# A change to a kernel

A Trainium2 kernel in raw Bass. Each change is traced through the code before it is run; then its result is given, and at the end why.

## The inputs

From the reference program:

~~~python
kernel_name = 'mk_xattn_ffn_d4_seqx_r8_a59b2f'
~~~

The reference program's inputs, by name, type and shape:

~~~text
x: float32 [32, 128, 128]
ctx_1024: float32 [32, 128, 128]
L0_xattn_Wg: float32 [128, 8]
L0_xattn_bg: float32 [8]
L0_xattn_W1: float32 [8, 128, 512]
L0_xattn_b1: float32 [8, 512]
L0_xattn_W2: float32 [8, 512, 128]
L0_xattn_b2: float32 [8, 128]
L0_ffn_centroids: float32 [8, 128]
L0_ffn_routing_bias: float32 [8]
L0_ffn_Wfc_r: float32 [8, 512, 128]
L0_ffn_Wproj_r: float32 [8, 128, 512]
L0_ffn_Wfc_sh: float32 [2, 512, 128]
L0_ffn_Wproj_sh: float32 [2, 128, 512]
L1_xattn_Wq: float32 [128, 128]
L1_xattn_bq: float32 [128]
L1_xattn_Wk: float32 [128, 128]
L1_xattn_bk: float32 [128]
L1_xattn_Wv: float32 [128, 128]
L1_xattn_bv: float32 [128]
L1_xattn_Wo: float32 [128, 128]
L1_xattn_bo: float32 [128]
L1_ffn_gate_w: float32 [8, 128]
L1_ffn_fc1_w: float32 [8, 512, 128]
L1_ffn_fc1_b: float32 [8, 1, 512]
L1_ffn_fc2_w: float32 [8, 512, 128]
L1_ffn_fc2_b: float32 [8, 1, 128]
L2_xattn_w_concat: float32 [128, 128]
L2_ffn_weight: float32 [128, 128]
L2_ffn_bias: float32 [128]
L3_xattn_Wq: float32 [16, 128, 8]
L3_xattn_Wk: float32 [16, 128, 8]
L3_xattn_Wv: float32 [16, 128, 8]
L3_xattn_Wo: float32 [128, 128]
L3_ffn_router_w: float32 [32, 128]
L3_ffn_router_bias: float32 [32]
L3_ffn_gate_w: float32 [32, 128, 128]
L3_ffn_up_w: float32 [32, 128, 128]
L3_ffn_down_w: float32 [32, 128, 128]
L3_ffn_sgate_w: float32 [512, 128]
L3_ffn_sup_w: float32 [512, 128]
L3_ffn_sdown_w: float32 [128, 512]
~~~

## The kernel

This version passes the check below. Parts that the changes do not touch are left out, as marked.

~~~python
from contextlib import ExitStack
import numpy as np
import concourse.bass as bass
from concourse import mybir
F32 = mybir.dt.float32
F32R = mybir.dt.float32r
BF16 = mybir.dt.bfloat16
F16 = mybir.dt.float16
FP8 = mybir.dt.float8e4
U32 = mybir.dt.uint32
I32 = mybir.dt.int32
ALU = mybir.AluOpType
ACT = mybir.ActivationFunctionType
AX = mybir.AxisListType
D = 128
TILES = 32
N = TILES * D
CH = 512
# ... lines 19 to 24 left out
HEADS = 16
# ... lines 26 to 34 left out
class Counter:
    def __init__(self, sem, base, per, slots):
        self.sem, self.base, self.per, self.slots = sem, base, per, slots
        self.credit = per * slots
    def done(self, i):
        return i * self.per + (self.base + self.per * (1 + self.slots))
    def free(self, i):
        return i * self.per + (self.base + self.per)
class Chain:
    def __init__(self, sem):
        self.sem, self.count = sem, 0
    def __call__(self, eng, instruction):
        self.count += 1
        instruction.then_inc(self.sem, 1)
        eng.wait_ge(self.sem, self.count)
class Core:
    def __init__(self, nc, ctx):
        self.nc, self.ctx, self.counters, self.chains, self.idle = nc, ctx, {}, {}, {}
        self.passed = ctx.enter_context(nc.semaphore("s_passed"))
    def sb(self, name, shape, dt=F32, ctx=None):
        return (ctx or self.ctx).enter_context(self.nc.sbuf_tensor(name, shape, dt))
    def ps(self, name, ctx, shape=(128, CH), dt=F32):
        return ctx.enter_context(self.nc.psum_tensor(name, list(shape), dt))
    def counter(self, name, items, per=1, slots=2):
        if name not in self.counters:
            made = sum(n not in SOFTWARE for n in (*self.counters, *self.idle))
            if name not in self.idle and (name in SOFTWARE or made < SEMAPHORES):
                self.idle[name] = [self.ctx.enter_context(self.nc.semaphore(f"s_{name}")), 0]
            old = name if name in self.idle else next(n for n in self.idle if n not in SOFTWARE)
            self.counters[name] = self.idle.pop(old)
        sem, base = self.counters[name]
        self.counters[name][1] += (items + slots) * per
        return Counter(sem, base, per, slots)
    def rest(self, *kept):
        for name in [n for n in self.counters if n not in kept]:
            self.idle[name] = self.counters.pop(name)
    def chain(self, name):
        if name not in self.chains:
            self.chains[name] = Chain(self.ctx.enter_context(self.nc.semaphore(f"s_{name}")))
# ... lines 74 to 82 left out
def front_phase(k, x, ctxT, router_w, router_b, turned_bias):
    nc = k.nc
    E, TOP2, SIZE, BLOCKS = 8, 2, PAIR_SIZE, PAIR_BLOCKS
    TPB = SIZE // D
    with ExitStack() as here:
# ... lines 88 to 102 left out
        high = k.counter("high", CHUNKS, slots=0)
# ... lines 104 to 120 left out
        def _(sp):
# ... lines 122 to 136 left out
            for by_column, by_row in turned_bias:
                sp.dma_start(by_row.rearrange("(e d) -> e d", d=D), by_column.rearrange("d e -> e d"),
                             allow_slow_non_contiguous=True).then_inc(k.b2_turned.sem, 16)
# ... lines 140 to 165 left out
        def _(act):
            nc.scalar.preload_act_table_set("sqrt_and_others")
            act.wait_ge(eps_ready.sem, eps_ready.done(0))
            for first, n in FRONT:
                chunks = range(first // TPC, (first + n) // TPC)
                for c in chunks:
                    part = cols(c, TPC)
                    act.wait_ge(merged.sem, merged.done(c))
                    act.activation(std[:, part], agg[:, part, 1], ACT.Sqrt, bias=k.eps[:]).then_inc(rooted.sem, 1)
                for c in chunks:
                    act.wait_ge(placed.sem, placed.done(c))
                    for i in range(c * TPC, c * TPC + TPC):
                        done = act.activation(k.rows[:, i, :D], k.X[:, cols(i, D)], ACT.Identity,
                                              bias=shift[:, i:i + 1], scale=rstd[:, i:i + 1])
                    done.then_inc(normed.sem, 1)
                for c in chunks:
                    act.activation(k.context[:, cols(c, TPC), 0, :], stage[:, c].rearrange("p (t q) -> p t q", q=D),
                                   ACT.Copy).then_inc(high.sem, 1)
# ... lines 184 to 186 left out
        def _(pe):
            pe.wait_ge(loaded.sem, loaded.done(1))
            pe.wait_ge(pair.ready.sem, pair.ready.done(0))
            def score(g):
# ... lines 191 to 194 left out
                if g >= 2:
                    pe.wait_ge(pair.kept.sem, pair.kept.done(g - 2))
                for t in range(n):
                    c, at = divmod(first + t, TPC)
# ... lines 199 to 208 left out
        def _(dve):
# ... lines 210 to 229 left out
            for g, (first, n) in enumerate(FRONT):
                chunks = range(first // TPC, (first + n) // TPC)
                dve.wait_ge(scored.sem, scored.done(g))
                dve.tensor_tensor(pair.by_tile(pair.scored[:, :n * E]), pair.by_tile(ps[g % 2][:, :n * E]),
                                  pair.every_tile(br[:], n), ALU.add).then_inc(pair.kept.sem, 1)
# ... lines 235 to 243 left out
            for c in range(CHUNKS):
                dve.wait_ge(high.sem, high.done(c))
# ... lines 246 to 250 left out
PAIR_BLOCKS = 39
FRONT_SENDS = 48
FRONT = ((0, 4), (4, 4), (8, 8), (16, 8), (24, 8))
# ... lines 254 to 256 left out
def send_pair(k, pool, m, sem):
    first, count = next((f, n) for f, n in FRONT if m < 2 * (f + n))
    j, t = divmod(m - 2 * first, count)
    i = first + t
    pool.indirect_dma_start(k.in_rows[:], bass.IndirectOffsetOnAxis(ap=k.sent_to[:, j, i:i + 1], axis=0),
                            k.rows[:, i], None).then_inc(sem, 16)
class PairChoice:
    HALF_UP = PAIR_SIZE / 2 - 0.5
    WHOLE = 1.5 * 2.0 ** 31
    def __init__(self, k, name, ctx):
        E = 8
        self.k, self.E = k, E
        self.scored = k.sb(f"{name}_scored", [128, WIDEST * E], F32, ctx)
        self.rev = k.sb(f"{name}_rev", [128, E], F32, ctx)
        self.ones, self.ahead = (k.sb(f"{name}_{w}", [128, D], BF16, ctx) for w in ("ones", "ahead"))
        self.starts = k.sb(f"{name}_starts", [128, 1], F32, ctx)
        self.chain_mask = {n: k.sb(f"{name}_chain_mask{n}", [128, E, n + 1], F32, ctx) for n in {n for _, n in FRONT}}
        self.best8 = k.sb(f"{name}_best8", [128, WIDEST, 8], F32, ctx)
        self.which8 = k.sb(f"{name}_which8", [128, WIDEST, 8], U32, ctx)
        self.picks = k.sb(f"{name}_picks", [128, 2, 2, WIDEST * E], BF16, ctx)
        self.counts, self.filled = (k.sb(f"{name}_{w}", [128, E * (WIDEST + 1)], F32, ctx) for w in ("counts", "filled"))
        self.whole, self.step_on, self.kept_end, self.held_end, self.begun, self.ended, self.next_row = \
            (k.sb(f"{name}_{w}", [128, E], F32, ctx)
             for w in ("whole", "step_on", "kept_end", "held_end", "begun", "ended", "next_row"))
        self.more, self.upto = (k.sb(f"{name}_{w}", [128, E + 1], F32, ctx) for w in ("more", "upto"))
        self.row, self.beyond = (k.sb(f"{name}_{w}", [128, WIDEST * E], F32, ctx) for w in ("row", "beyond"))
        self.products = k.sb(f"{name}_products", [128, 2, WIDEST * E], F32, ctx)
        self.at = k.sb(f"{name}_at", [128, 2, WIDEST], F32, ctx)
        self.tab = k.sb(f"{name}_tab", [128, 2], F32, ctx)
        self.diag = k.sb(f"{name}_diag", [128, 2, 128], F32, ctx)
        self.full = k.sb(f"{name}_full", [128, 128], F32, ctx)
        self.limit = k.sb(f"{name}_limit", [128, PAIR_BLOCKS], F32, ctx)
        self.ready = k.counter("rev_ready", 1, slots=0)
        self.kept = k.counter("kept", len(FRONT), slots=0)
        self.picked = k.counter("picked", len(FRONT), slots=0)
        self.shifted = k.counter("gates_shifted", len(FRONT), slots=0)
        self.ranked = k.counter("ranked", len(FRONT), slots=0)
        self.placed = k.counter("rows_placed", len(FRONT), slots=0)
        self.tabled = k.counter("tabled", 1, slots=0)
        self.table_out = k.counter("table_spread", 1, slots=0)
# ... lines 297 to 303 left out
        E = self.E
# ... lines 305 to 317 left out
        for mask, at in ((self.ahead, 0), (self.ones, WIDEST * self.E)):
# ... lines 319 to 331 left out
    def pick(self, dve, link, g):
        k, E = self.k, self.E
        first, n = FRONT[g]
        tiles = bass.ds(first, n)
        dve.wait_ge(self.kept.sem, self.kept.done(g))
# ... lines 337 to 347 left out
        dve.tensor_tensor(k.gates[:, :2, tiles].rearrange("p j t -> p t j"), self.best8[:, :n, :2],
                          self.best8[:, :n, 0:1].to_broadcast([128, n, 2]), ALU.subtract).then_inc(self.shifted.sem, 1)
    def place(self, dve, link, g, ps):
        k, E = self.k, self.E
        first, n = FRONT[g]
# ... lines 353 to 374 left out
        dve.tensor_copy(k.sent_to[:, :2, bass.ds(first, n)], self.at[:, :, :n]).then_inc(self.placed.sem, 1)
    def advance(self, dve, link, g):
        E, more, upto, n = self.E, self.more, self.upto, FRONT[g][1]
        after = FRONT[min(g + 1, len(FRONT) - 1)][1]
# ... lines 379 to 384 left out
    def table(self, dve, link, ps):
        k, tpb = self.k, PAIR_SIZE // D
        blocks = PAIR_BLOCKS
# ... lines 388 to 398 left out
        link(dve, dve.tensor_scalar(k.expert_of[:, :blocks], ps[:, :blocks], float(self.E - 1), None, ALU.min))
        link(dve, dve.tensor_copy(self.limit[:], ps[:, 128:128 + blocks]))
        link(dve, dve.tensor_tensor(k.used[:, :blocks * tpb].rearrange("p (b t) -> p b t", t=tpb),
                                    k.slot[:, :tpb].unsqueeze(1).to_broadcast([128, blocks, tpb]),
                                    spread(self.limit[:], tpb), ALU.is_lt))
    def weigh(self, dve, link, red):
        gates = self.k.gates[:, :2]
        link(dve, dve.tensor_reduce(red[:], gates.rearrange("p j t -> p t j"), AX.X, ALU.add))
        link(dve, dve.tensor_scalar(red[:], red[:], 1e-12, None, ALU.max))
        link(dve, dve.reciprocal(red[:], red[:]))
# ... lines 409 to 415 stand in the diff
        got = k.sb(f"{name}_got", [128, SLOTS, TPC, routed * D], F32, here) if routed else None
        bst = k.sb(f"{name}_bst", [128, TILES, 6], F32, here)
        agg = k.sb(f"{name}_agg", [128, TILES, 2], F32, here)
        std, rstd, shift = (k.sb(f"{name}_{w}", [128, TILES], F32, here) for w in ("std", "rstd", "shift"))
        ring = None if rows else k.sb(f"{name}_xn", [128, 4, TPC, D], F32, here)
        xs = k.sb(f"{name}_xs", [128, 2, CH], F32, here) if router else None
        psb = [k.ps(f"{name}_psb{u}", here) for u in range(4)]
        psl = [k.ps(f"{name}_psl{u}", here) for u in range(2)]
        brought = [k.counter(f"brought{u}", CHUNKS // SLOTS, 16, slots=0) if routed else None for u in range(SLOTS)]
        weighed = k.counter("row_weighed", CHUNKS * (TPC + 1) * bool(routed), slots=0)
# ... lines 426 to 434 left out
        high = k.counter("high", CHUNKS * columns, slots=0)
        low = k.counter("low", CHUNKS * columns, slots=0)
        scored = k.counter("scored", CHUNKS * bool(router), slots=0)
        kept = k.counter("kept", CHUNKS * bool(router), slots=0)
        n_loads = 0
        if router:
            wr_dram, br_dram, E, logits = router
# ... lines 442 to 445 left out
        def normal(c, t):
            if rows:
                return k.rows[:, c * TPC + t, :D]
            return ring[:, c % 4, t]
        if n_loads or routed:
            @block.sync
            def _(sp):
                if router:
                    sp.dma_start(wr[:], wr_dram).then_inc(loaded.sem, 16)
                if routed:
                    for c in range(CHUNKS):
# ... lines 457 to 462 stand in the diff
        def _(act):
            nc.scalar.preload_act_table_set("sqrt_and_others")
            def root(c):
                part = cols(c, TPC)
                act.wait_ge(merged.sem, merged.done(c))
                act.activation(std[:, part], agg[:, part, 1], ACT.Sqrt, bias=k.eps[:]).then_inc(rooted.sem, 1)
            def scale(c):
                act.wait_ge(placed.sem, placed.done(c))
                if c >= 4 and not rows:
# ... lines 472 to 477 left out
            def take(c):
                act.wait_ge(turned.sem, turned.done(c))
                if router:
                    if c >= 2:
                        act.wait_ge(scored.sem, scored.done(c - 2))
                        if columns:
                            act.wait_ge(low.sem, low.done(c - 2))
                    act.activation(xs[:, c % 2], psb[c % 4][:], ACT.Copy).then_inc(taken.sem, 1)
                if columns:
                    act.activation(k.xn[:, 0, cols(c)], psb[c % 4][:], ACT.Copy).then_inc(high.sem, 1)
# ... lines 488 to 505 left out
        def _(pe):
            if n_loads:
                pe.wait_ge(loaded.sem, loaded.done(n_loads - 1))
            def turn(c):
# ... lines 510 to 512 left out
                if c >= 4 and columns:
                    pe.wait_ge(high.sem, high.done(c - 4))
                    if not router:
                        pe.wait_ge(low.sem, low.done(c - 4))
# ... lines 517 to 519 left out
            def product(c):
                pe.wait_ge(taken.sem, taken.done(c))
                if c >= 2:
                    pe.wait_ge(kept.sem, kept.done(c - 2))
# ... lines 524 to 541 left out
        def _(dve):
# ... lines 543 to 572 left out
            def split(c):
                if columns:
                    dve.wait_ge(high.sem, high.done(c))
# ... lines 576 to 579 left out
                    dve.tensor_tensor(k.xn[:, 1, cols(c)], source, k.xn[:, 0, cols(c)].bitcast(F32), ALU.subtract) \
                        .then_inc(low.sem, 1)
                if router:
                    dve.wait_ge(scored.sem, scored.done(c))
                    dve.tensor_copy(logits[:, cols(c, TPC * E)], psl[c % 2][:, :TPC * E]).then_inc(kept.sem, 1)
# ... lines 585 to 603 left out
CUT = 63
OUT_ROWS = TOP * N + 95 * 256
EARLY = 6
def send_rows(k, pool, m, sem):
# ... lines 608 to 614 stand in the diff
    PARTS = N // size
    sort = E > 8
    tpb = size // D
    with ExitStack() as here:
# ... lines 619 to 627 left out
        before = k.sb(f"{name}_before", [128, 128], BF16, here)
# ... lines 629 to 645 left out
        at = k.sb(f"{name}_at", [128, top, TILES], F32, here)
# ... lines 647 to 671 left out
        if bias is not None:
            @block.sync
            def _(sp):
                sp.nop().then_inc(loaded.sem, loaded.credit)
                sp.dma_start(br[:], bias.partition_broadcast(128)).then_inc(loaded.sem, 16)
                sp.wait_ge(loaded.sem, loaded.done(0))
        @block.gpsimd
        def _(pool):
# ... lines 680 to 688 left out
            const(pool, pool.iota(k.rows[:, :, D:D + top], [[top * D, TILES], [1, top]], base=0,
                                  channel_multiplier=top, allow_small_or_imprecise_dtypes=True))
            const(pool, pool.iota(k.ids[:, :blocks * tpb], [[D, blocks * tpb]], base=top * N, channel_multiplier=1))
            const(pool, pool.memset(chain_mask[:], 1.0))
            const(pool, pool.memset(chain_mask[:].rearrange("p (e l) -> p e l", l=L)[:, :, 0:1], 0.0))
            if cap is not None:
                const(pool, pool.iota(first_row[:], [[cap, E]], base=0, channel_multiplier=0,
                                      allow_small_or_imprecise_dtypes=True))
# ... lines 697 to 708 stand in the diff
                act.activation(work[:], eq[:], ACT.Sigmoid).then_inc(curved.sem, 1)
                act.wait_ge(shifted.sem, shifted.done(1))
                act.activation(tops[:], tops[:], ACT.Exp).then_inc(curved.sem, 1)
            elif rule == "logits" or sort:
# ... lines 713 to 734 left out
        def _(dve):
# ... lines 736 to 744 left out
            elif rule == "softmax" and not sort:
                link(dve, dve.tensor_reduce(red[:], v3(logits[:]), AX.X, ALU.max))
                dve.tensor_tensor(v3(eq[:]), v3(logits[:]), spread(red[:], E), ALU.subtract).then_inc(shifted.sem, 1)
# ... lines 748 to 785 left out
            def weights():
# ... lines 787 to 791 left out
                if rule != "softmax" or sort:
                    last = rule == "sigmoid"
                    link(dve, dve.tensor_reduce(red[:], tops[:].rearrange("p j t -> p t j"), AX.X, ALU.max))
                    dve.tensor_tensor(tops[:], tops[:], red[:].unsqueeze(1).to_broadcast([128, top, TILES]),
                                      ALU.subtract).then_inc(shifted.sem, 1)
# ... lines 797 to 862 left out
            link(dve, dve.scalar_tensor_tensor(tab[:, 1:2], here_b, -float(size), tab[:, 1:2], ALU.mult, ALU.add))
# ... lines 864 to 866 left out
            link(dve, dve.tensor_copy(k.expert_at[:, :blocks], ps_tab[:, :blocks]))
            link(dve, dve.tensor_scalar(k.expert_of[:, :blocks], ps_tab[:, :blocks], float(E - 1), None, ALU.min))
            link(dve, dve.tensor_copy(limit[:, :blocks], ps_tab[:, 128:128 + blocks]))
            link(dve, dve.tensor_tensor(k.used[:, :blocks * tpb].rearrange("p (b t) -> p b t", t=tpb),
# ... lines 871 to 877 stand in the diff
    UP = FT * D
    HB = 2 * CH
    B = 256
    TPB = B // D
    func = {"relu": ACT.Relu, "gelu": ACT.Gelu}[kind]
    steps = CHUNKS * shared
    many = max(fixed, 1)
    loads = blocks // many
    RAW = 5
    ROWS_IN = 6
    OUT = 4
    with ExitStack() as here:
        raw = k.sb(f"{name}_raw", [128, RAW, WC], F32, here)
        xr = k.select[:, :2 * ROWS_IN * TPB * DW].bitcast(F32).rearrange("p (s t d) -> p s t d", s=ROWS_IN, d=DW)
# ... lines 892 to 895 left out
        b1 = k.sb(f"{name}_b1", [128, RAW, FT], F32, here) if bias else None
        b2 = k.sb(f"{name}_b2", [128, RAW, D], F32, here) if bias else None
        psu = [k.ps(f"{name}_psu{u}", here, (128, HB)) for u in range(2)]
# ... lines 899 to 913 stand in the diff
            second = k.counter("second_product", steps)
            evac = k.counter("y_evacuated", CHUNKS)
            zturned = k.counter("y_turned", CHUNKS)
            zout = k.counter("y_kept", CHUNKS, slots=1)
        per = 16 * (3 if bias else 1)
        sent = k.counter("rows_sent", TILES * top - early, 16, slots=0)
        zeroed = k.counter("zeroed", int(clear_last), slots=0)
        w_in = [k.counter(f"w_in{v}", -(-(loads - v) // RAW), per, slots=0) for v in range(RAW)]
        x_in = [k.counter(f"x_in{v}", -(-(blocks - v) // ROWS_IN), 16, slots=0) for v in range(ROWS_IN)]
        y_out = [k.counter(f"y_out{v}", -(-(blocks - v) // OUT), 16 * TPB, slots=0) for v in range(OUT)]
# ... lines 924 to 926 left out
        kept = k.counter("x_kept", blocks, slots=0)
# ... lines 928 to 935 left out
        def _(sp):
            if bias:
                sp.wait_ge(k.b2_turned.sem, k.b2_turned.done(1))
            def fetch_weights(n):
                v = n % RAW
                if n >= RAW:
# ... lines 942 to 949 stand in the diff
                    sp.dma_start(b1[:, v], bias[0][:, bass.ds(e * FT, FT)]).then_inc(w_in[v].sem, 16)
                    sp.dma_start(b2[:, v], bias[1][bass.ds(e * D, D)].partition_broadcast(128)) \
                        .then_inc(w_in[v].sem, 16)
            def fetch_rows(b):
                v = b % ROWS_IN
                if b >= ROWS_IN:
                    sp.wait_ge(turned.sem, turned.done(b - ROWS_IN))
# ... lines 957 to 965 stand in the diff
            for b in range(ROWS_IN):
                fetch_rows(b)
            for b in range(blocks):
                if b + ROWS_IN < blocks:
# ... lines 970 to 973 left out
                if clear_last and b < LAST_BLANKS:
# ... lines 975 to 981 left out
        def _(pool):
# ... lines 983 to 991 left out
            for v in range(OUT):
                pool.wait_ge(y_out[v].sem, y_out[v].done((blocks - 1 - v) // OUT))
        @block.tensor
        def _(pe):
            def shared_up(t):
                n, c = t % shared, t // shared
                xh, xl = (k.xn[:, part, c * CH:c * CH + CH] for part in range(2))
                pe.wait_ge(low.sem, low.done(n))
# ... lines 1000 to 1035 left out
            def turn(b):
                pe.wait_ge(x_in[b % ROWS_IN].sem, x_in[b % ROWS_IN].done(b // ROWS_IN))
                if b > 0:
                    pe.wait_ge(kept.sem, kept.done(b - 1))
# ... lines 1040 to 1042 left out
            def up(b):
                n = load_of(b)
                pe.wait_ge(w_in[n % RAW].sem, w_in[n % RAW].done(n // RAW))
                pe.wait_ge(kept.sem, kept.done(b))
# ... lines 1047 to 1077 left out
        def _(act):
            def shared_curve(t):
                for p in range(2):
# ... lines 1081 to 1083 left out
                    for dst in (hf[:, p], hh[:, t % 2, p * HB:p * HB + HB]):
                        for f in range(2):
                            half = slice(f * CH, f * CH + CH)
                            last = act.activation(dst[:, half], psu[p][:, half], func)
# ... lines 1088 to 1096 stand in the diff
            for b in range(blocks):
                v = load_of(b) % RAW
                if b >= 2:
                    act.wait_ge(b_second.sem, b_second.done(b - 2))
                for p in range(2):
                    act.wait_ge(b_first.sem, b_first.done(2 * b + p))
                    if bias:
# ... lines 1104 to 1111 left out
        def _(dve):
            def split_h(t):
                for p in range(2):
                    part = slice(p * HB, p * HB + HB)
                    dve.wait_ge(acted.sem, acted.done(2 * t + p))
                    dve.tensor_tensor(hl[:, t % 2, part], hf[:, p], hh[:, t % 2, part].bitcast(F32), ALU.subtract) \
# ... lines 1118 to 1121 left out
                dve.tensor_copy(ys[:, o % 2], psy[o % 2][:]).then_inc(evac.sem, 1)
            def add_shared(o):
                dve.wait_ge(zturned.sem, zturned.done(o))
                dve.tensor_tensor(k.X[:, cols(o)], k.X[:, cols(o)], psz[:], ALU.add).then_inc(zout.sem, 1)
# ... lines 1126 to 1134 stand in the diff
                    if new:
                        evacuate(t // shared - 1)
                    if t + 1 < steps:
                        split_h(t + 1)
# ... lines 1139 to 1142 left out
            def keep_x(b):
# ... lines 1144 to 1146 left out
                dve.tensor_copy(xt[:, b % 2], pst[:, :B]).then_inc(kept.sem, 1)
# ... lines 1148 to 1177 left out
def gated_phase(k, name, E, top, w_dram, shared, choice, out):
    nc = k.nc
    WC = 3 * D
# ... lines 1181 to 1183 left out
    NP = NT // 2
# ... lines 1185 to 1190 left out
    with ExitStack() as here:
        wres = k.arena[:, :E * WC]
        weights_end = k.sb(f"{name}_experts_end", [128, E * WC - 2 * N], F32, here)
        wh = k.sb(f"{name}_wh", [128, shared, WC], F32R, here)
        wl = k.sb(f"{name}_wl", [128, shared, WC], F32R, here)
# ... lines 1196 to 1199 left out
        raw = k.sb(f"{name}_raw", [128, WC], F32, here)
# ... lines 1201 to 1224 left out
        first = k.counter("first_product", steps)
# ... lines 1226 to 1236 left out
        kept = k.counter("x_kept", 2 * NP, slots=0)
# ... lines 1238 to 1259 left out
        def _(sp):
            def fetch(q):
                if q % NP == 0:
                    for place in range(4):
                        sp.wait_ge(choice.sent[place].sem, choice.sent[place].done((q // NP + 1) * TPC * top - 1))
                if q >= XIN:
                    sp.wait_ge(turned.sem, turned.done(q - XIN))
                sp.dma_start(xr[:, q % XIN], k.last_rows[q * UP:(q + 1) * UP].rearrange("(t p) d -> p t d", p=D)) \
                    .then_inc(x_in[q % XIN].sem, 16)
            for q in range(XIN):
                fetch(q)
            for q in range(2 * NP):
                if q + XIN < 2 * NP:
                    fetch(q + XIN)
                if 24 <= q < 24 + 5 * shared and q % 5 == 4:
# ... lines 1275 to 1277 left out
                    sp.dma_start(raw[:], w_dram[:, (E + n) * WC:(E + n + 1) * WC]).then_inc(w_in.sem, 16)
# ... lines 1279 to 1286 left out
        def _(pool):
            for m in range(HROWS):
                if m == 8:
                    last_norm.normalise(pool, CHUNKS - 1)
                if m >= 8:
                    pool.wait_ge(kept.sem, kept.done((m - 8) * 3 // 4))
# ... lines 1293 to 1307 left out
        def _(pe):
# ... lines 1309 to 1350 left out
            def one(p, stage):
                tiles = (2 * p, 2 * p + 1)
                if stage == "turn":
                    pe.wait_ge(x_in[p % XIN].sem, x_in[p % XIN].done(p // XIN))
                    if p >= 1:
                        pe.wait_ge(kept.sem, kept.done(p - 1))
# ... lines 1357 to 1359 left out
                elif stage == "first":
                    pe.wait_ge(kept.sem, kept.done(p))
# ... lines 1362 to 1411 left out
        def _(act):
            for s in (gated, hhigh):
                act.nop().then_inc(s.sem, s.credit)
            def split_columns(c):
                act.activation(k.xn[:, 0, cols(c)], k.columns[:, 1, cols(c)], ACT.Copy).then_inc(xhigh.sem, 1)
# ... lines 1417 to 1420 left out
            def high(t):
                act.wait_ge(hidden.sem, hidden.done(t))
                act.wait_ge(second.sem, second.free(t))
                act.activation(hh[:, t % 4], hf[:, t % 2], ACT.Copy).then_inc(hhigh.sem, 1)
# ... lines 1425 to 1434 left out
            def one(p, stage):
                if stage == "turn":
# ... lines 1437 to 1439 left out
                    act.activation(xt[:, p % 2], pst, ACT.Copy).then_inc(kept.sem, 1)
# ... lines 1441 to 1465 left out
            def split_weights(n):
                act.wait_ge(w_in.sem, w_in.done(n))
                act.activation(wh[:, n], raw[:], ACT.Copy).then_inc(whigh.sem, 1)
# ... lines 1469 to 1480 left out
        def _(dve):
# ... lines 1482 to 1494 left out
            def split_weights(n):
                dve.wait_ge(whigh.sem, whigh.done(n))
                dve.tensor_tensor(wl[:, n], raw[:], wh[:, n].bitcast(F32), ALU.subtract).then_inc(wlow.sem, 1)
# ... lines 1498 to 1592 left out
def attention_phase(k, name, kind, w_q=None, w_k=None, w_v=None, w_o=None, b_q=None, b_k=None, b_v=None, b_o=None,
# ... lines 1594 to 1601 left out
    with ExitStack() as here:
# ... lines 1603 to 1617 left out
        if project:
            wraw = k.Y[:, :3 * D]
            wh = k.sb(f"{name}_wh", [D, 3 * D], F32R, here)
            wl = k.sb(f"{name}_wl", [D, 3 * D], F32R, here)
        if stable:
            ptmp = k.sb(f"{name}_ptmp", [128, CH], F32, here)[:]
            bias = k.sb(f"{name}_bias", [128, 3], F32, here)
# ... lines 1625 to 1698 left out
        def _(sp):
# ... lines 1700 to 1704 left out
            if stable:
                for n, b in enumerate((b_q, b_k, b_v)):
                    sp.dma_start(bias[:, n:n + 1], b).then_inc(loaded.sem, 16)
# ... lines 1708 to 1757 left out
        def _(pool):
# ... lines 1759 to 1766 left out
            def split(i, u, q):
# ... lines 1768 to 1775 left out
                pool.tensor_tensor(out[:, 1], ptmp, out[:, 0].bitcast(F32), ALU.subtract).then_inc(ready.sem, 1)
# ... lines 1777 to 1814 left out
        def _(pe):
# ... lines 1816 to 1819 left out
            def chunk_piece(i, u, q):
# ... lines 1821 to 1837 left out
                mm3(pe, psm[:], wh[:, w], wl[:, w], xh, xl).then_inc(pieces.sem, 1)
# ... lines 1839 to 1908 left out
        def _(act):
# ... lines 1910 to 1914 left out
            def chunk_piece(i, u, q):
# ... lines 1916 to 1920 left out
                if stable:
                    act.activation(vtmp[:], psm[:], ACT.Identity, bias=bias[:, 2:3]).then_inc(piece_out.sem, 1)
                else:
                    act.activation(vtmp[:], psm[:], ACT.Copy).then_inc(piece_out.sem, 1)
            def scores(i, j, g):
# ... lines 1926 to 1934 left out
                if stable:
                    act.wait_ge(probs.sem, probs.free(n))
                    act.activation(expd[:, g], rot[:, g % 2], ACT.Ln, bias=1.0).then_inc(curve.sem, 1)
# ... lines 1938 to 1942 left out
            def take_raw(i, j):
                act.wait_ge(values.sem, values.done(batch(i, j)))
                act.wait_ge(rawturned.sem, rawturned.free(batch(i, j)))
                act.activation(oraw[:, j % 2], pso[j % 2][:, :2 * D], ACT.Copy).then_inc(rawtaken.sem, 1)
# ... lines 1947 to 2079 left out
class ChunkNorm:
    def __init__(self, k, name, ctx, xhat, tiles=TILES, by_act=False, kept=None):
        def small(what, *shape):
            if kept is None:
                return k.sb(f"{name}_{what}", [128, 2, TPC, *shape], F32, ctx)
            return kept.take(2 * TPC * int(np.prod(shape))).rearrange("p (u t m) -> p u t m" if shape else
                                                                      "p (u t) -> p u t", u=2, t=TPC)
        self.k, self.xhat, self.by_act = k, xhat, by_act
        self.shift = k.sb(f"{name}_shift", [128, 2, TPC], F32, ctx) if by_act else None
        self.placed = k.counter(f"{name}_shifted", CHUNKS, slots=0) if by_act else None
        self.bst, self.agg = small("bst", 6), small("agg", 2)
        self.root, self.log, self.var, self.fix, self.rstd = (small(w) for w in ("root", "log", "var", "fix", "rstd"))
        self.stats = k.counter(f"{name}_stats", tiles, slots=0)
        self.merged = k.counter(f"{name}_merged", tiles, slots=0)
        self.logged = k.counter(f"{name}_logged", CHUNKS, slots=0)
        self.rooted = k.counter(f"{name}_rooted", CHUNKS, slots=0)
        self.steps = 6 if by_act else 5
        self.refined = k.counter(f"{name}_refined", self.steps * CHUNKS, slots=0)
        self.normed = k.counter(f"{name}_normed", CHUNKS, slots=0)
        self.turned = k.counter(f"{name}_turned", CHUNKS, slots=0)
# ... lines 2100 to 2142 left out
    def scale(self, act, c):
# ... lines 2144 to 2147 left out
        for t in range(TPC):
            last = act.activation(self.xhat[:, t], self.k.X[:, cols(c * TPC + t, D)], ACT.Identity,
                                  bias=self.shift[:, u, t:t + 1], scale=self.rstd[:, u, t:t + 1])
# ... lines 2151 to 2156 left out
class LastNorm(ChunkNorm):
    def __init__(self, k, shift, places, sent, earlier):
        self.k, self.by_act, self.places, self.sent, self.earlier = k, True, places, sent, earlier
        self.bst, self.agg, self.root, self.log = earlier.bst, earlier.agg, earlier.root, earlier.log
        self.var, self.fix, self.rstd = earlier.var, earlier.fix, earlier.rstd
        self.shift = shift
        self.steps = 6
        self.placed = k.counter("nd_shifted", CHUNKS, slots=0)
        self.stats = k.counter("nd_stats", TILES, slots=0)
        self.merged = k.counter("nd_merged", TILES, slots=0)
        self.logged = k.counter("nd_logged", CHUNKS, slots=0)
        self.rooted = k.counter("nd_rooted", CHUNKS, slots=0)
        self.refined = k.counter("nd_refined", self.steps * CHUNKS, slots=0)
        self.normed = k.counter("nd_normed", CHUNKS, slots=0)
        self.turned = k.counter("nd_turned", CHUNKS, slots=0)
# ... lines 2172 to 2180 left out
    def scale(self, act, c):
# ... lines 2182 to 2186 left out
        for t in range(TPC):
            last = act.activation(self.places[c % 4][:, t], self.k.X[:, cols(c * TPC + t, D)], ACT.Identity,
                                  bias=self.shift[:, u, t:t + 1], scale=self.rstd[:, u, t:t + 1])
# ... lines 2190 to 2199 left out
class Kept:
    def __init__(self, area):
        self.area, self.at = area, 0
# ... lines 2203 to 2205 left out
class Choice:
    WORDS = 3960
    def __init__(self, k):
        E = LAST_E
        self.k, self.E = k, E
        kept = Kept(k.kept)
        k.got = kept.take(2 * TPC * 2 * D).rearrange("p (s t d) -> p s t d", s=2, t=TPC)
        k.xh4 = kept.take(CH).rearrange("p (t d) -> p t d", d=D)
        flat = kept.take(CH)
        k.xo16 = flat.bitcast(F16).rearrange("p (s c) -> p s c", s=2)
        wide = k.got[:, 1].rearrange("p t d -> p (t d)")
        self.rows = [wide[:, :CH].rearrange("p (t d) -> p t d", d=D), wide[:, CH:].rearrange("p (t d) -> p t d", d=D),
                     k.xh4, flat.rearrange("p (t d) -> p t d", d=D)]
        self.small = kept.take(D)
        self.wr, self.br, self.rev = (kept.take(E) for _ in range(3))
        self.ones, self.ahead = (kept.take(D // 2).bitcast(BF16) for _ in range(2))
        self.places = kept.take(2)
        self.best8 = kept.take(TPC * 8).rearrange("p (t m) -> p t m", m=8)
        self.which8 = kept.take(TPC * 8).bitcast(U32).rearrange("p (t m) -> p t m", m=8)
        self.chosen = kept.take(TPC * TOP).rearrange("p (t j) -> p t j", j=TOP)
        self.at = kept.take(TPC * TOP).rearrange("p (j t) -> p j t", j=TOP)
        self.state = kept.take(8 * E).rearrange("p (s e) -> p s e", e=E)
        grown = kept.take(2 * (E + 1))
        self.more, self.upto = grown[:, :E + 1], grown[:, E + 1:]
        self.shift = kept.take(2 * TPC).rearrange("p (u t) -> p u t", t=TPC)
        self.norm_area = kept
        self.begun, self.ended, self.held_end = (self.state[:, m] for m in range(3))
        self.filled = self.state[:, 3:8]
        self.scored = self.small
        self.whole, self.begin, self.step_on, self.kept_end = (self.small[:, cols(m, E)] for m in range(4))
        half = CH // 2
        self.products = k.scratch[:, :half]
        self.picks = [k.scratch[:, at:at + half].bitcast(BF16).rearrange("p (j w) -> p j w", j=TOP) for at in (CH, half)]
        self.row = k.scratch[:, CH + half:CH + half + D]
        self.beyond = k.scratch[:, CH + half + D:2 * CH]
        self.diag = k.scratch[:, :D // 2].bitcast(BF16)
        self.tab = k.scratch[:, D:D + 1]
        self.by_e = k.scratch[:, D + E:D + 2 * E]
# ... lines 2244 to 2250 left out
        self.columns = k.counter("columns_kept", CHUNKS, slots=0)
        self.routed = k.counter("logits", CHUNKS, slots=0)
# ... lines 2253 to 2265 left out
        made, E = self.k.chain("constants"), self.E
# ... lines 2267 to 2285 left out
        E = self.E
# ... lines 2287 to 2297 left out
        for mask, at in ((self.ahead, 0), (self.ones, D)):
# ... lines 2299 to 2312 left out
    def choose(self, dve, n, slot, psn):
        k, E, link, last, by_tile, every_tile = self.k, self.E, self.link, self.last, self.by_tile, self.every_tile
# ... lines 2315 to 2377 left out
        for first, shift, slots in ((0, 44, (3, 4)), (2, 46, (2, 3))):
# ... lines 2379 to 2382 left out
            if (c := chunk_at(n, shift + slots[1] // 4)) is not None and slot == slots[1] % 4:
                link(dve, dve.tensor_reduce(self.at[:, first:first + 2],
                                            products.rearrange("p (j t e) -> p j t e", j=2, e=E), AX.X, ALU.add))
                if first == 2:
                    dve.tensor_copy(k.sent_to[:, :TOP, cols(c, TPC)], self.at).then_inc(self.placed.sem, 1)
# ... lines 2388 to 2398 left out
def stream_phase(k, name, wo_first, ctx_tok, quant, w_q, w_k, w_v, wo_second, router, w_experts):
# ... lines 2400 to 2411 left out
    with ExitStack() as here:
        ring = k.sb(f"{name}_ring", [128, SLOTS, GROUPS, 4, 2 * D], F32R, here)
        k.kept = k.sb("kept", [128, Choice.WORDS], F32, here)
# ... lines 2415 to 2423 left out
        wh = k.sb(f"{name}_wh", [D, 3 * D], F32R, here)
        wl = k.sb(f"{name}_wl", [D, 3 * D], F32R, here)
# ... lines 2426 to 2446 left out
        before = ChunkNorm(k, "na", None, xh4, kept=choice.norm_area)
        middle = ChunkNorm(k, "nb", here, xh5, by_act=True)
        after = ChunkNorm(k, "nc", here, xh6)
# ... lines 2450 to 2514 left out
        def _(sp):
# ... lines 2516 to 2570 left out
            sp.dma_start(choice.wr, router[0]).then_inc(choice.router_in.sem, 16)
            sp.dma_start(choice.br, router[1].partition_broadcast(128)).then_inc(choice.router_in.sem, 16)
# ... lines 2573 to 2614 left out
        def _(pool):
# ... lines 2616 to 2628 left out
            def split(n):
# ... lines 2630 to 2635 left out
                if q == KEYS:
                    pool.wait_ge(mov_out[c % 2].sem, mov_out[c % 2].done(c // 2))
                    high, low = (k.context[:, cols(c, TPC), part, :] for part in range(2))
                    source = tmp[:, 0].rearrange("p (t d) -> p t d", d=D)
                else:
                    high, low = (k.xn[:, part, cols(c)] for part in range(2))
                    source = tmp[:, 0]
                pool.wait_ge(piece_out.sem, piece_out.done(piece(C, q)))
                pool.tensor_copy(high, source).then_inc(tmp_high.sem, 1)
                pool.wait_ge(tmp_high.sem, tmp_high.done(m))
                pool.tensor_tensor(low, source, high.bitcast(F32), ALU.subtract).then_inc(split_ready.sem, 1)
# ... lines 2647 to 2663 left out
            def bias(c):
# ... lines 2665 to 2719 left out
        def _(pe):
# ... lines 2721 to 2755 left out
            def chunk_piece(n):
# ... lines 2757 to 2774 left out
                mm3(pe, psm[:], wh[:, w], wl[:, w], xh, xl).then_inc(pieces.sem, 1)
# ... lines 2776 to 2801 left out
            def times_v(n, o):
# ... lines 2803 to 2807 left out
                at = 2 * D * (n % 2) + D * o
# ... lines 2809 to 2891 left out
        def _(act):
# ... lines 2893 to 2907 left out
            def own_rows(s):
                act.activation(ring[ROWS:, slot_of(s)].rearrange("p g h q -> p (g h) q"), spread(own[ROWS:], 2 * D),
                               ACT.Copy).then_inc(owned.sem, 1)
            def high(norm, done, c, free=None):
# ... lines 2912 to 2914 left out
                act.activation(k.xn[:, 0, cols(c)], psn[:], ACT.Copy).then_inc(done.sem, 1)
            def chunk_piece(n):
# ... lines 2917 to 2921 left out
                if q == TURN:
                    act.wait_ge(padded.sem, padded.done(2 * (BPC * (C - 2) + BPC - 1) + 1))
                    act.activation(vx[:, C % 2].rearrange("p b d -> p (b d)"), psm[:], ACT.Copy).then_inc(piece_out.sem, 1)
# ... lines 2925 to 2930 left out
                act.activation(tmp[:, int(q == VALUES)], psm[:], ACT.Copy).then_inc(piece_out.sem, 1)
# ... lines 2932 to 2948 left out
            def take(n):
# ... lines 2950 to 2952 left out
                act.activation(ot[:, n % 2], psr[:, :D], ACT.Copy).then_inc(otaken.sem, 1)
            def item(n):
# ... lines 2955 to 2978 left out
                if (c := chunk_at(n, 8)) is not None:
# ... lines 2980 to 2982 left out
                    act.activation(o16, psn[:], ACT.Copy).then_inc(rounded.sem, 1)
# ... lines 2984 to 3003 left out
        def _(dve):
# ... lines 3005 to 3024 left out
            def split_max(n):
                high, low = mxs[:, n % 2, :HEADS], mxs[:, n % 2, HEADS:]
# ... lines 3027 to 3029 left out
                dve.tensor_copy(high, mx[:, n % 2]).then_inc(max_high.sem, 1)
                dve.wait_ge(max_high.sem, max_high.done(n))
                dve.tensor_tensor(low, mx[:, n % 2], high.bitcast(F32), ALU.subtract).then_inc(max_split.sem, 1)
# ... lines 3033 to 3047 left out
            def low(norm, high, done, c):
                dve.wait_ge(high.sem, high.done(c))
# ... lines 3050 to 3122 left out
            dve.tensor_tensor(wq[:], wf, step, ALU.subtract).then_inc(wquant.sem, 1)
            low(before, high4, low4, 1)
            dve.tensor_copy(wh[:], wraw).then_inc(wh_done.sem, 1)
            dve.wait_ge(wh_done.sem, wh_done.done(0))
            dve.tensor_tensor(wl[:], wraw, wh[:].bitcast(F32), ALU.subtract).then_inc(wl_done.sem, 1)
# ... lines 3128 to 3136 left out
def network(nc, a, out):
    with ExitStack() as ctx:
        k = Core(nc, ctx)
        k.X = k.sb("X", [128, N])
        k.rows = k.sb("Y", [128, TILES, DW])
        k.Y = k.rows[:].rearrange("p t w -> p (t w)")[:, :N]
        with ExitStack() as same:
            k.columns = k.sb("columns", [128, 2, N], F32, same)
# ... lines 3145 to 3154 left out
        k.select = k.sb("select", [128, MAXE * D], BF16)
# ... lines 3156 to 3166 left out
        k.b2_turned = k.counter("b2_turned", 2, 16, slots=0)
        k.last_rows = nc.dram_tensor("last_rows", (2 * LAST_TILES * D, D), F32, kind="Internal").ap()
        k.last_blank = k.counter("last_blank_rows", LAST_BLANKS, 16, slots=0)
        def logits(E):
            return k.scratch[:, :TILES * E]
        front_phase(k, a["x"], a["ctxT"], a["L0x_Wg"], a["L0x_bg"],
                    ((a["L0x_b2"], b2_rows[0]), (a["L1f_b2"], b2_rows[1])))
# ... lines 3174 to 3185 stand in the diff
        k.rest("b2_turned", "last_blank_rows")
        norm_phase(k, "n3", router=(a["L1f_gT"], None, 8, logits(8)), rows=True, columns=False)
        k.rest("b2_turned", "last_blank_rows")
        route_phase(k, "r3", 8, 2, logits(8), "softmax", blocks=32, size=256, cap=2 * N // 8)
        k.rest("b2_turned", "last_blank_rows")
        moe_phase(k, "m3", "relu", 8, 2, 32, a["L1f_w"], bias=(a["L1f_b1"], b2_rows[1]), fixed=4, clear_last=True)
        k.rest("b2_turned", "last_blank_rows")
# ... lines 3193 to 3251 left out
~~~

## The check

Each version is built for the chip and then run in the instruction-level simulator with its race detector on. The run must end, and the outputs must be finite and agree with the reference within bounds. A version can fail by a data race, a semaphore race, a deadlock, NaN or inf, wrong values, a read of memory that it has not written, or a refusal by the build. The simulator fills memory that was never written with NaN and refuses most reads of bytes that still belong to an earlier tile.

## Change 1, to the kernel above

~~~diff
--- before.py
+++ after.py
@@ -409,7 +409,7 @@
         link(dve, dve.tensor_tensor(gates, gates, red[:].unsqueeze(1).to_broadcast([128, 2, TILES]), ALU.mult))
 def returned_rows(k, c, count):
     return k.out_rows[c * CH * count:(c + 1) * CH * count].rearrange("(t p j) d -> p t (j d)", p=D, j=count)
-def norm_phase(k, name, routed=0, add_xn=False, router=None, rows=False, columns=True):
+def norm_phase(k, name, routed=0, add_xn=False, router=None, rows=False, columns=True, ahead=None):
     nc = k.nc
     SLOTS = 4
     with ExitStack() as here:
@@ -457,6 +457,8 @@
                         if c >= SLOTS:
                             sp.wait_ge(weighed.sem, weighed.done((c - SLOTS + 1) * (TPC + 1) - 1))
                         sp.dma_start(got[:, c % SLOTS], returned_rows(k, c, routed)).then_inc(brought[c % SLOTS].sem, 16)
+                if ahead:
+                    ahead.fetch(sp)
                 if n_loads:
                     sp.wait_ge(loaded.sem, loaded.done(n_loads - 1))
         @block.scalar
@@ -608,7 +610,27 @@
     j, i = divmod(m, TILES)
     pool.indirect_dma_start(k.in_rows[:], bass.IndirectOffsetOnAxis(ap=k.sent_to[:, j, i:i + 1], axis=0),
                             k.rows[:, i], None).then_inc(sem, 16)
-def route_phase(k, name, E, top, logits, rule, blocks, size=CH, bias=None, cap=None):
+class SharedWeights:
+    def __init__(self, k, name, ctx, w_dram, count, first, words):
+        self.w_dram, self.count, self.first, self.words = w_dram, count, first, words
+        self.raw = k.select[:, :2 * count * words].bitcast(F32).rearrange("p (n w) -> p n w", n=count)
+        self.wh, self.wl = (k.sb(f"{name}_{w}", [128, count, words], F32R, ctx) for w in ("wh", "wl"))
+        self.came = k.counter("shared_in", count, 16, slots=0)
+        self.high = k.counter("shared_high", count, slots=0)
+        self.low = k.counter("shared_low", count, slots=0)
+    def fetch(self, sp):
+        for n in range(self.count):
+            at = (self.first + n) * self.words
+            sp.dma_start(self.raw[:, n], self.w_dram[:, at:at + self.words]).then_inc(self.came.sem, 16)
+    def take_high(self, act):
+        act.wait_ge(self.came.sem, self.came.done(self.count - 1))
+        for n in range(self.count):
+            act.activation(self.wh[:, n], self.raw[:, n], ACT.Copy).then_inc(self.high.sem, 1)
+    def take_low(self, pool):
+        for n in range(self.count):
+            pool.wait_ge(self.high.sem, self.high.done(n))
+            pool.tensor_tensor(self.wl[:, n], self.raw[:, n], self.wh[:, n].bitcast(F32), ALU.subtract).then_inc(self.low.sem, 1)
+def route_phase(k, name, E, top, logits, rule, blocks, size=CH, bias=None, cap=None, ahead=None):
     nc = k.nc
     W = TILES * E
     L = TILES * (top if cap else 1)
@@ -697,12 +719,16 @@
                 const(pool, pool.iota(spare[:].rearrange("p j t -> p (j t)"), [[128, top * TILES]], base=E * cap,
                                       channel_multiplier=1, allow_small_or_imprecise_dtypes=True))
             pool.nop().then_inc(ready.sem, 1)
+            if ahead:
+                ahead.take_low(pool)
             pool.wait_ge(first_places.sem, first_places.done(0))
             for m in range(EARLY):
                 send_rows(k, pool, m, sent.sem)
         @block.scalar
         def _(act):
             act.nop().then_inc(curved.sem, curved.credit)
+            if ahead:
+                ahead.take_high(act)
             act.wait_ge(shifted.sem, shifted.done(0))
             if rule == "sigmoid":
                 act.activation(val[:], logits[:], ACT.Sigmoid)
@@ -871,7 +897,7 @@
                                         k.slot[:, :tpb].unsqueeze(1).to_broadcast([128, blocks, tpb]),
                                         spread(limit[:, :blocks], tpb), ALU.is_lt))
 def moe_phase(k, name, kind, E, top, blocks, w_dram, bias=None, shared=0, fixed=0, send=send_rows, early=EARLY,
-              clear_last=False):
+              clear_last=False, ahead=None):
     nc = k.nc
     FT = 4
     WC = 2 * FT * D
@@ -899,15 +925,11 @@
         psy = [k.ps(f"{name}_psy{u}", here) for u in range(2)]
         pst = k.ps(f"{name}_pst", here)
         if shared:
-            wh = k.sb(f"{name}_wh", [128, shared, WC], F32R, here)
-            wl = k.sb(f"{name}_wl", [128, shared, WC], F32R, here)
+            wh, wl, low = ahead.wh, ahead.wl, ahead.low
             hh = k.sb(f"{name}_hh", [128, 2, 2 * HB], F32R, here)
             hl = k.sb(f"{name}_hl", [128, 2, 2 * HB], F32R, here)
             ys = k.sb(f"{name}_ys", [128, 2, CH], F32, here)
             psz = k.ps(f"{name}_psz", here)
-            s_in = k.counter("shared_in", shared, 16, slots=0)
-            high = k.counter("shared_high", shared, slots=0)
-            low = k.counter("shared_low", shared, slots=0)
             first = k.counter("first_product", 2 * steps)
             acted = k.counter("acted", 2 * steps)
             hsplit = k.counter("h_split", 2 * steps)
@@ -942,8 +964,6 @@
                     sp.wait_ge(b_second.sem, b_second.done((n - RAW + 1) * many - 1))
                     if bias:
                         sp.wait_ge(b_out.sem, b_out.done((n - RAW + 1) * many - 1))
-                elif n < shared:
-                    sp.wait_ge(low.sem, low.done(n))
                 e = n if fixed else sp.value_load(k.expert_of[0:1, n:n + 1], min_val=0, max_val=E - 1)
                 sp.dma_start(raw[:, v], w_dram[:, bass.ds(e * WC, WC)]).then_inc(w_in[v].sem, 16)
                 if bias:
@@ -957,9 +977,6 @@
                     sp.wait_ge(placed.sem, placed.done(b - ROWS_IN))
                 sp.dma_start(xr[:, v], k.in_rows[b * B:b * B + B].rearrange("(t p) d -> p t d", p=D)) \
                     .then_inc(x_in[v].sem, 16)
-            for n in range(shared):
-                sp.dma_start(raw[:, n], w_dram[:, (E + n) * WC:(E + n + 1) * WC]).then_inc(s_in.sem, 16)
-                sp.wait_ge(s_in.sem, s_in.done(n))
             for n in range(min(RAW, loads)):
                 fetch_weights(n)
             sp.wait_ge(sent.sem, sent.done(TILES * top - early - 1))
@@ -1088,9 +1105,6 @@
                     last.then_inc(acted.sem, 1)
             if shared:
                 act.nop().then_inc(acted.sem, acted.credit)
-                for n in range(shared):
-                    act.wait_ge(s_in.sem, s_in.done(n))
-                    act.activation(wh[:, n], raw[:, n], ACT.Copy).then_inc(high.sem, 1)
                 for t in range(steps):
                     shared_curve(t)
                 act.wait_ge(hsplit.sem, hsplit.done(2 * steps - 1))
@@ -1126,9 +1140,6 @@
             if shared:
                 for s in (hsplit, evac, zout):
                     dve.nop().then_inc(s.sem, s.credit)
-                for n in range(shared):
-                    dve.wait_ge(high.sem, high.done(n))
-                    dve.tensor_tensor(wl[:, n], raw[:, n], wh[:, n].bitcast(F32), ALU.subtract).then_inc(low.sem, 1)
                 split_h(0)
                 for t in range(steps):
                     new = t > 0 and t % shared == 0
@@ -3174,12 +3185,15 @@
         k.rest("b2_turned", "last_blank_rows")
         moe_phase(k, "m0", "relu", 8, 2, 39, a["L0x_w"], bias=(a["L0x_b1"], b2_rows[0]), send=send_pair, early=FRONT_SENDS)
         k.rest("b2_turned", "last_blank_rows")
-        norm_phase(k, "n1", routed=2, add_xn=True, router=(a["L0f_cT"], None, 8, logits(8)), rows=True)
-        k.rest("b2_turned", "last_blank_rows")
-        route_phase(k, "r1", 8, 2, logits(8), "sigmoid", blocks=39, size=256, bias=a["L0f_rb"])
-        k.rest("b2_turned", "last_blank_rows")
-        moe_phase(k, "m1", "gelu", 8, 2, 39, a["L0f_w"], shared=2)
-        k.rest("b2_turned", "last_blank_rows")
+        kept = ("b2_turned", "last_blank_rows")
+        with ExitStack() as same:
+            ahead = SharedWeights(k, "m1", same, a["L0f_w"], 2, 8, 8 * D)
+            norm_phase(k, "n1", routed=2, add_xn=True, router=(a["L0f_cT"], None, 8, logits(8)), rows=True, ahead=ahead)
+            k.rest(*kept, "shared_in", "shared_high", "shared_low")
+            route_phase(k, "r1", 8, 2, logits(8), "sigmoid", blocks=39, size=256, bias=a["L0f_rb"], ahead=ahead)
+            k.rest(*kept, "shared_in", "shared_high", "shared_low")
+            moe_phase(k, "m1", "gelu", 8, 2, 39, a["L0f_w"], shared=2, ahead=ahead)
+        k.rest(*kept)
         norm_phase(k, "n2", routed=2)
         k.rest("b2_turned", "last_blank_rows")
         attention_phase(k, "a1", "stablemax", *(a[f"L1x_W{w}"] for w in "qkvo"), *(a[f"L1x_b{w}"] for w in "qkvo"))
~~~

### Trace

1. The diff, in order.
 - `norm_phase` gains `ahead`, and its sync block calls `ahead.fetch(sp)`.
 - `SharedWeights` is new: `raw` is a float view of `k.select`, `wh` and `wl` are F32R, and the counters are `shared_in`, `shared_high`, `shared_low`.
 - `route_phase` gains `ahead`: Pool runs `take_low` and Activation runs `take_high`.
 - `moe_phase` takes `wh, wl, low` from `ahead`. It loses its own tensors and counters, the `elif n < shared` wait, the `s_in` loads, and the high and low splits.
 - `network` allocates `ahead` around n1, r1 and m1, and keeps three more counters across two `rest` calls.

2. Shapes. `WC = 2*FT*D = 2*4*128 = 1024`, and the call passes `8 * D = 1024` words, count 2, first 8. `raw` takes `2*2*1024 = 4096` BF16 elements, bitcast to 2048 floats and split into n=2, w=1024. Load n=0 reads DRAM columns 8192:9216 and n=1 reads 9216:10240. The old loop read `(E + n) * WC` with E=8, which is the same range. Does `k.select` hold 4096 elements? It has `MAXE * D`, and `MAXE` is in a line left out. `xr` already takes `2*6*2*DW = 24*DW`, more than 3072 because `DW` exceeds D by at least `top`. `MAXE = 32` would fit exactly. The printed lines neither refute nor prove the size.

3. Writers before readers. `raw[:, 0]` and `raw[:, 1]` are written by two sync DMAs, each adding 16 to `came`. With slots=0, `done(i) = base + 16*(i+1)`. `take_high` waits for `done(1) = base+32`, the full total, before either read. Two DMAs share one semaphore, and the Trainium skill's DMA page warns that an intermediate value can be filled by the later DMA. The only wait is for both complete, so that hazard does not arise.

4. The high and low parts. Activation writes `wh[:, 0]`, then `wh[:, 1]`, with `high` at base+1 and base+2. Pool waits for `high.done(0) = base+1`, reads `raw[:, 0]` and `wh[:, 0]`, writes `wl[:, 0]` and adds one to `low`; then n=1 at base+2. In m1, PE waits `low.done(n)`, with n = `t % shared` in 0 and 1. Each `low` increment follows `high`, so `wh[:, n]` is covered by that wait too. The counters are the same objects in all phases, so bases agree.

5. Operand legality. Pool reads and writes only SBUF here, float inputs and an F32R output; `pool.tensor_tensor(low, source, high.bitcast(F32), ALU.subtract)` in the stream phase has the same form, with `low` a slice of `k.xn`. The activation writes F32R from float, as the removed line did. `wh` and `wl` start at partition 0 over 128 partitions. No operand is in PSUM.

6. Is there a cycle? Sync in n1 issues the two loads after the `weighed` waits, which DVE satisfies without any of the new counters. In r1, Activation waits for `came`, already issued in n1. Pool waits for `high` from Activation. Pool increments `ready` before `take_low`, so DVE is not held by it. Activation reaches `shifted` after two copies, and `shifted` comes from DVE, which waits on nothing in `take_high` in the printed lines. No cycle results.

7. Who else uses `k.select` while `raw` lives, from the n1 load to Pool's last read in r1? The printed users are `xr` in m0 and m1. In m0 its rows are read by PE turns that feed work m0 must finish, and m0 is a phase earlier. In m1, `fetch_rows` first waits for `sent.done(TILES*top - early - 1)`. Those later sends are issued by Pool in m1, after the r1 block, so `take_low` and its reads precede them.

8. Could DVE in r1 write `k.select` for its masks? Activation's reads would be covered by `curved`, but Pool's read of `raw[:, 1]` would have only `low`, which DVE does not await. Lines 748 to 785 and 797 to 862 are left out. No printed line of `route_phase` or `norm_phase` names `k.select`, so the suspicion has no printed second access. It stays the open risk.

9. Removed waits. `elif n < shared: sp.wait_ge(low.sem, low.done(n))` kept expert loads n=0 and 1 from overwriting the m1 `raw`, which the splits were reading. Those splits now read the `k.select` view, so `fetch_weights(0)` and `fetch_weights(1)` write slots with no reader. `raw` for n=2 to 4 never had that wait. The removed `s_in` wait guarded only the old loads.

10. Semaphore bookkeeping. After m0, `rest` frees everything but two counters, so the three new ones are obtained before n1 starts. `rest(*kept, "shared_in", "shared_high", "shared_low")` holds them through n1 and r1, and none of n1, r1 and m1 requests those names again. `k.rest(*kept)` then releases all three after their full totals, 32, 2 and 2, have been added. `low` at base+2 is implied by PE's waits.

11. Space. `wh` and `wl` are 8 KiB each per partition, 16 KiB together, now also live in n1 and r1. n1 holds `got` at 16 KiB and `xs` at 4 KiB plus small tensors. m1 already held these 16 KiB beside `raw` at 20 KiB and `hh` and `hl` at 16 KiB each. n1 stays well under m1, whose total is unchanged. Allocation nests properly, since `same` encloses the phases and the earlier `same` is closed before `k.select`.

12. Weighing. Values, counts and waits agree with the old computation. The riskiest new access is Pool's read of `raw[:, 1]` in r1: its data is closed by `high.done(1)` after `came.done(1)`, and its overwrite in m1 by the `sent` wait, with only unseen routing lines able to contradict. The forecast is a pass, with a data race on `k.select` as the main alternative.

Verdict before the run: it passes the check (chance of passing: 69 in 100).

### Result

The version passed the check. It also gave the right result on a Trainium2 chip.

## Why change 1 passed

A near version failed with a semaphore race:

~~~text
SemaphoreRace: Activation (I-4492) waits for semaphore $171 s_shared_in >= 16, which can be met by SP (I-3950) (incremented it to 16) and also by SP (I-3951) (incremented it to 32): on hardware the wait may pass after either.
~~~

From that version to this one:

~~~diff
--- before.py
+++ after.py
@@ -624,6 +624,6 @@
             sp.dma_start(self.raw[:, n], self.w_dram[:, at:at + self.words]).then_inc(self.came.sem, 16)
     def take_high(self, act):
+        act.wait_ge(self.came.sem, self.came.done(self.count - 1))
         for n in range(self.count):
-            act.wait_ge(self.came.sem, self.came.done(n))
             act.activation(self.wh[:, n], self.raw[:, n], ACT.Copy).then_inc(self.high.sem, 1)
     def take_low(self, pool):
~~~

The easiest place to break was the wait on `came`. `fetch` issues two loads back to back on one semaphore: `.then_inc(self.came.sem, 16)` runs for n=0 and n=1 with no wait between.

The near version waited for `self.came.done(n)` before each copy, which for n=0 is 16. Its message says `s_shared_in >= 16` can be met by SP (I-3950), to 16, and also by SP (I-3951), to 32. The Trainium skill's DMA page gives the mechanism: up to 16 engines post their increments separately, so the second load's early ones can fill the first's count. `raw[:, 0]` could then be read before it has fully landed. That outcome on the chip was not run for the near version.

Here `act.wait_ge(self.came.sem, self.came.done(self.count - 1))` precedes both copies and asks for 32, the sum of both loads, so no partial mix meets it.

The old kernel could wait per load because sync itself ran `sp.wait_ge(s_in.sem, s_in.done(n))` after each load, so only one was in flight. That line is removed, and the wait for the total replaces its protection. The rule comes from the message and the DMA page together. Behind it, `take_low` waits on `self.high.done(n)`.

The trace in hindsight. Step 3 decided it: it named the two loads on one semaphore, cited the partial-count hazard and closed it with `done(1) = base+32`.

A false step, harmless. Step 7 says "The printed users are `xr` in m0 and m1", but `moe_phase` also runs as m3, so `xr` uses `k.select` there too, after this group.

The size doubt of step 2 rested on `MAXE`, which is left out, and the mask doubt of step 8 on left-out routing lines. The pass settles both for the checker, and the correct chip result agrees. Step 3 did not say that the old loads were separated by sync's own `s_in` wait, which is why per-load waits were sound before.

To carry over. When a change moves loads so that several DMAs on one semaphore are in flight together, check whether a removed wait on the issuing queue used to separate them. If it did, and nothing else orders the loads that a wait does not count after that wait or after the loads that it counts, each remaining wait must ask for the total of all of them, or each load needs its own semaphore.
